# A change to a kernel

A Trainium2 kernel in raw Bass. Each change is traced through the code before it is run; then its result is given, and at the end why.

## The inputs

From the reference program:

~~~python
kernel_name = 'mk_gnn_preln_d2_gnn_r8_0a64fb'
~~~

The reference program's inputs, by name, type and shape:

~~~text
x: float32 [12500, 32]
src: int32 [212500]
dst: int32 [212500]
edge_attr_32: float32 [212500, 32]
edge_attr_4: float32 [212500, 4]
L0_gnn_weight: float32 [32, 32]
L0_gnn_bias: float32 [32]
L1_gnn_W1: float32 [32, 64]
L1_gnn_b1: float32 [64]
L1_gnn_W2: float32 [64, 256]
L1_gnn_b2: float32 [256]
L1_gnn_si_w0: float32 [8, 8]
L1_gnn_si_w1: float32 [8, 8]
~~~

## The kernel

This version passes the check below. Parts that the changes do not touch are left out, as marked.

~~~python
from contextlib import ExitStack
import numpy as np
import concourse.bass as bass
from concourse import mybir
ALU = mybir.AluOpType
ACT = mybir.ActivationFunctionType
F32 = mybir.dt.float32
BF16 = mybir.dt.bfloat16
I32 = mybir.dt.int32
AX = mybir.AxisListType.X
P = 128
N_NODES, N_EDGES = 12500, 212500
FEAT, HID, MUL = 32, 64, 8
BR = 4
BLOCK = P * BR
BLOCKS = -(-N_NODES // BLOCK)
NR = BLOCKS * BR
NODES = P * NR
BR_LOG, BLOCK_LOG = BR.bit_length() - 1, BLOCK.bit_length() - 1
TILES = 8
CHUNK = TILES * P
RING = 4
CHUNKS = -(-N_EDGES // (CHUNK * RING)) * RING
ITERS = CHUNKS // RING
WIN = 68
ACC_W = NODES + WIN
EARLY = 28
EARLY_ITERS = EARLY // RING
A_ITERS = EARLY // 2
A_UNITS = A_ITERS * (RING + 2)
REG_ITERS = ITERS - EARLY_ITERS
UNITS = ((0, 0), (0, 1), (1, 0), (0, 2), (0, 3), (1, 1))
LOOK = 1
FIRST_ROWS = 2
N_PARAMS = 8 + RING
EPS = 1e-5
ALPHA, C110, SI_SCALE = 0.25, 1.0 / np.sqrt(3.0), 1.0 / np.sqrt(float(MUL))
HB = 16
QUAD = 4
QUADS = HB // QUAD
HBATCH = CHUNKS * TILES // HB
TABLE_PARTS = 5
PART_BLOCKS = BLOCKS // TABLE_PARTS
EARLY_LINKS = 6
CENTRED = 4
MID_LINKS = 24
MW = 56
GROUP = 16
GROUP_LOG = GROUP.bit_length() - 1
GROUPS = -(-NODES // (P * GROUP))
MADE = TILES - 1
M_ALL = RING * (REG_ITERS - A_ITERS)
CLEAR = ACC_W // (REG_ITERS - A_ITERS)
CLEARED = CLEAR * (REG_ITERS - A_ITERS)
def gnn_program(nc, x_rows, src_all, src_chunks, src_rows, dst_all, dst_chunks, edge_t, sh_chunks,
                w_l0, b_l0, w1, b1, w2, skip_w, sel_a, sel_b, ident_in, out):
    assert EARLY % RING == 0 and REG_ITERS > A_ITERS + 1
    assert BLOCKS % TABLE_PARTS == 0
    assert CHUNKS % (2 * HB // TILES) == 0 and CHUNKS % 2 == 0
    with ExitStack() as ctx:
        def sb(name, shape, dt=F32):
            return ctx.enter_context(nc.sbuf_tensor(name, shape, dt))
        def sem(name):
            return ctx.enter_context(nc.semaphore(name))
        table1 = nc.dram_tensor("table1", [NODES, FEAT], F32).ap()
        table2 = nc.dram_tensor("table2", [NODES, FEAT], F32).ap()
        bounds = nc.dram_tensor("bounds", [2, CHUNKS], F32).ap()
        ps = ctx.enter_context(nc.psum_tensor("ps", [P, 8, 512], F32))
        W_BANK, R_BANK, H_BANK, S_BANK = 0, 2, 4, 6
        KEY_BANK = H_BANK + 1
# ... lines 71 to 78 left out
        dst_rel = sb("dst_rel", [P, CHUNKS * TILES])
        row_i = sb("row_i", [1, 3, CHUNKS], I32)
        mm_c = sb("mm_c", [CHUNKS // 2, 2, 2])
        iota_all = sb("iota_all", [P, P])
        part = sb("part", [P, 1])
        idx = sb("idx", [P, RING, TILES], I32)
        g = sb("g", [P, RING, TILES, FEAT + 1])
        sh = sb("sh", [P, RING, TILES, 4])
        onehot = sb("onehot", [P, 2, TILES, WIN])
        zero, one = sb("zero", [P, 1]), sb("one", [P, 1])
        dst_x = sb("dst_x", [P, TILES])
        ef = sb("ef", [P, CHUNK])
        hid = sb("hid", [P, 2, 512])
        q = sb("q", [P, 2, 2, 6, 4, MUL])
# ... lines 93 to 104 left out
        w2_s = sb("w2_s", [P, 4 * MUL * MUL])
        sel_a_s = sb("sel_a_s", [P, FEAT])
        sel_b_s = sb("sel_b_s", [96, FEAT])
        hist = acc_b[:, :].bitcast(BF16)
        T_ALL = CHUNKS * TILES
        o = 0
        dig_p = msg_b[:, :, :, :].rearrange("p b t k -> p (b t k)").bitcast(BF16)[:, 0:T_ALL]
        dig_r, o = hist[:, o:o + T_ALL], o + T_ALL
        oh_p, o = hist[:, o:o + 2 * P * HB].rearrange("p (b q j t) -> p b q j t", b=2, q=QUADS, t=QUAD), o + 2 * P * HB
        oh_r, o = hist[:, o:o + 2 * NR * HB].rearrange("p (b q j t) -> p b q j t", b=2, q=QUADS, t=QUAD), o + 2 * NR * HB
        zero_b, o = hist[:, o:o + P], o + P
        early_at = -(-o // 2)
        early = acc_b[:, early_at:early_at + EARLY * TILES * FEAT]
        assert early_at + EARLY * TILES * FEAT <= ACC_W
        iotas = prod_a[:, :, :, :].rearrange("p b t k -> p (b t k)").bitcast(BF16)
        iota_p = iotas[:, 0:P * QUAD].rearrange("p (j t) -> p j t", t=QUAD)
        iota_r = iotas[:, P * QUAD:(P + NR) * QUAD].rearrange("p (j t) -> p j t", t=QUAD)
        dst_i, src_i, src_p, src_b, src_r = (acc_a[:, k * T_ALL:(k + 1) * T_ALL].bitcast(I32) for k in range(5))
        flat_b = prod_b[:, :, :, :, :, :].rearrange("p h g t o i -> p (h g t o i)")
        dst_c = flat_b[0:CHUNKS // 2, 0:2 * CHUNK].bitcast(I32).rearrange("q (s e) -> q s e", s=2)
        early_src = ef[:, :].bitcast(I32)
        early_digit = flat_b[:, 0:CHUNK].bitcast(I32)
        early_sel = flat_b[:, CHUNK:CHUNK + TILES * NR].rearrange("p (t r) -> p t r", r=NR)
        early_p = hid[:, :, :].rearrange("p b e -> p (b e)")
        early_r_all = msg_b[:, :, :, :].rearrange("p b t k -> p (b t k)")
        early_r = early_r_all[:, 0:TILES * NR].rearrange("p (t r) -> p t r", r=NR)
        whole = acc_b[:, T_ALL // 2:T_ALL // 2 + GROUPS * GROUP * FEAT].rearrange("p (k w) -> p k w", k=GROUPS)
        assert T_ALL // 2 + GROUPS * GROUP * FEAT <= early_at
        flat_a = prod_a[:, :, :, :].rearrange("p b t k -> p (b t k)")
        o = GROUPS * P
        source = flat_a[:, 0:o].bitcast(BF16).rearrange("p (b k e) -> p b k e", b=2, e=P)
        chosen = flat_a[:, o:o + FEAT * GROUP].rearrange("p (f b) -> p f b", b=GROUP)
        o += FEAT * GROUP
        key = ps[:, KEY_BANK, 0:P].bitcast(I32)
        keys = flat_a[:, o:o + RING * P].bitcast(I32).rearrange("p (j e) -> p j e", e=P)
        assert o + RING * P <= 2 * TILES * P
        assert (P + NR) * QUAD <= 2 * o
        PIECE = GROUPS * GROUP * FEAT // A_ITERS
        assert PIECE * A_ITERS == GROUPS * GROUP * FEAT
        after_mid = 3 * BR * FEAT
        after_split = after_mid + GROUPS * GROUP * FEAT // 2
        flat_xc = xc[:, :, :].rearrange("p r f -> p (r f)")
        split = [split_s[:, 0, :, :], split_s[:, 1, :, :],
                 flat_xc[:, after_mid:after_split].bitcast(BF16).rearrange("p (k w) -> p k w", k=GROUPS)]
        bound = flat_xc[:, after_split:after_split + 2 * CHUNKS].rearrange("p (k c) -> p k c", k=2)
        assert after_split + 2 * CHUNKS <= NR * FEAT
        low_i = acc_a[:, 5 * T_ALL:5 * T_ALL + CHUNKS].bitcast(I32)
        flat_q = q[:, :, :, :, :, :].rearrange("p b h g t i -> p (b h g t i)")
        early_g = flat_q[:, 0:TILES * (FEAT + 1)].rearrange("p (t f) -> p t f", f=FEAT + 1)
        later_w = 2 * CHUNKS
        later = early_r_all[0:1, 0:2 * later_w].rearrange("a (b c) -> a b c", b=2)
        early_norm = flat_q[:, TILES * (FEAT + 1):TILES * (FEAT + 2)]
        early_mean = flat_q[:, TILES * (FEAT + 2):TILES * (FEAT + 3)]
        early_x = flat_q[:, TILES * (FEAT + 3):TILES * (2 * FEAT + 3)].rearrange("p (t f) -> p t f", f=FEAT)
        src_loaded, dst_loaded, dstc_loaded, x_loaded, par_loaded = (
            sem(n) for n in ("src_loaded", "dst_loaded", "dstc_loaded", "x_loaded", "par_loaded"))
        bounds_done, bounds_out, bounds_in = sem("bounds_done"), sem("bounds_out"), sem("bounds_in")
        iota_done = sem("iota_done")
        hist_ready, hist_used, degrees_done = sem("hist_ready"), sem("hist_used"), sem("degrees_done")
        dve_chain = sem("dve_chain")
        zero_made = sem("zero_made")
        means_made, rows_centred, rows_squared, variances_made = (
            sem(n) for n in ("means_made", "rows_centred", "rows_squared", "variances_made"))
        params_clear = sem("params_clear")
        zero_ready, acc_a_clear, weights_scaled = sem("zero_ready"), sem("acc_a_clear"), sem("weights_scaled")
        kept = sem("kept")
        early_src_in, early_digits = sem("early_src_in"), sem("early_digits")
        early_p_ready, early_norm_psum, early_g_ready = (
            sem("early_p_ready"), sem("early_norm_psum"), sem("early_g_ready"))
        table1_ready, table1_out = sem("table1_ready"), sem("table1_out")
        table2_ready, table2_out = sem("table2_ready"), sem("table2_out")
        idx_in = [sem(f"idx_in{j}") for j in range(RING)]
        sh_in = [sem(f"sh_in{j}") for j in range(RING)]
        ef_in = [sem(f"ef_in{j}") for j in range(RING)]
        gathered = [sem(f"gathered{j}") for j in range(RING)]
        onehot1_ready, seg1_done, added1 = sem("onehot1_ready"), sem("seg1_done"), sem("added1")
        squares1_made, joined1 = sem("squares1_made"), sem("joined1")
        mid_ready = sem("mid_ready")
        keys_in = [sem(f"keys_in{j}") for j in range(RING)]
# ... lines 184 to 203 left out
        def by_block(dram):
            return dram.rearrange("(b p r) f -> p b r f", p=P, r=BR)
        def blocks_of(tile):
            return tile[:, :, :].rearrange("p (b r) f -> p b r f", r=BR)
        def wait(eng, s, value):
            if not isinstance(value, int) or value > 0:
                eng.wait_ge(s, value)
        def over_iterations(eng, body):
            body(0)
            with eng.Fori(1, ITERS - 1) as i:
                body(i)
            body(ITERS - 1)
        def final_blocks(eng, c):
            return eng.value_load(row_i[0:1, 2, bass.ds(c, 1)], min_val=0, max_val=BLOCKS - 1)
        def next_block(eng, done, final, finish):
            with eng.If(final > eng.snap(done, min_val=0, max_val=BLOCKS)):
                finish(eng.snap(done, min_val=0, max_val=BLOCKS - 1))
                eng.reg_add(done, done, 1)
        def other_blocks(eng, done, finish):
            with eng.Fori(eng.snap(done, min_val=0, max_val=BLOCKS - 1), BLOCKS) as b:
                finish(nc.s_assert_within(b, min_val=0, max_val=BLOCKS - 1))
        def counter(eng, name):
            reg = eng.alloc_register(name)
            eng.reg_mov(reg, 0)
            return reg
        def ef_of(j):
            return ef[64 * (j % 2):64 * (j % 2) + 64, 512 * (j // 2):512 * (j // 2) + 512]
        def by_column(staged):
            return staged.rearrange("f (p r) -> f r p", r=BR)
        def block_rows(dram, b):
            return by_block(dram)[:, bass.ds(b, 1), :, :].rearrange("p b r f -> p (b r) f")
        def block_columns(tile, b):
            return tile[:, bass.ds(b * BR, BR), :]
        assert BLOCK <= CHUNK and 2 * BLOCK <= NR * FEAT
        staged1 = ef[0:FEAT + 1, 0:BLOCK]
        flat_hn = hn[:, :, :].rearrange("p r f -> p (r f)")
        staged2 = [flat_hn[:, 0:BLOCK], flat_hn[0:96, BLOCK:2 * BLOCK]]
        mid_ps = ps[:, W_BANK, 0:BR * (FEAT + 1)].rearrange("p (r f) -> p r f", f=FEAT + 1)
        fin_ps = ps[:, S_BANK, 256:256 + BR * FEAT].rearrange("p (r f) -> p r f", f=FEAT)
        GATH = 16 * TILES
        def taken(alone):
            return TILES - 1 if alone else TILES
        def landed1(i, alone):
            first_table = GATH * EARLY_ITERS
            if alone:
                return 16 * taken(True) * i + (first_table + GATH * A_ITERS - 16 * taken(True) * (A_ITERS - 1))
            return GATH * i + (first_table + GATH)
        def landed2(i):
            return GATH * i + (landed1(REG_ITERS - 1, True) + GATH)
        def number(i, j):
            return RING * i + (j - RING * A_ITERS)
        w_ps = [ps[:, W_BANK + 2 * b:W_BANK + 2 * b + 2, :].rearrange("p b (u w) -> p (b u) w", w=256)
                for b in range(2)]
        block = ctx.enter_context(nc.Block())
        @block.sync
        def _(sp):
# ... lines 260 to 277 left out
            def load0(i):
                for j in range(RING):
                    sp.wait_ge(gathered[j], GATH * (i + 1))
                    sp.dma_start(idx[:, j, :], load_from(src_chunks, RING * i + RING + j)).then_inc(idx_in[j], 16)
            def load_key(c, j):
                row = src_rows[c:c + 1, MADE * P:] if isinstance(c, int) else src_rows[bass.ds(c, 1), MADE * P:]
                sp.dma_start(keys[:, j, :], row.to_broadcast([P, P])).then_inc(keys_in[j], 16)
            def load1(i, alone):
                for j in range(RING):
                    sp.wait_ge(gathered[j], landed1(i, alone))
                    sp.dma_start(idx[:, j, :], load_from(src_chunks, RING * i + (EARLY + RING + j))).then_inc(idx_in[j], 16)
                    if alone:
                        sp.wait_ge(key_ready, number(i, j) + 1)
                        load_key(RING * i + (EARLY + RING + j), j)
            def load_from(dram, c):
                return dram[c] if isinstance(c, int) else dram[bass.ds(c, 1)].rearrange("a p k -> (a p) k")
            with sp.Fori(0, EARLY_ITERS - 1) as i:
                load0(i)
            sp.dma_start(early_src, src_rows[0:1, :].to_broadcast([P, CHUNK])).then_inc(early_src_in, 16)
            load0(EARLY_ITERS - 1)
            sp.wait_ge(bounds_done, 2)
# ... lines 299 to 325 left out
            def store(b):
                sp.wait_ge(out_ready, b + 1)
                sp.dma_start(block_rows(out, b), block_columns(xc, b)).then_inc(out_stored, 16)
# ... lines 329 to 344 left out
        def _(pool):
            pool.iota(iota_all[:, :], [[1, P]], base=0, channel_multiplier=0,
                      allow_small_or_imprecise_dtypes=True).then_inc(iota_done, 1)
            pool.iota(part[:, :], [[1, 1]], base=0, channel_multiplier=1,
                      allow_small_or_imprecise_dtypes=True).then_inc(iota_done, 1)
            def gather(i, table, iteration, free, tiles=TILES):
                for j in range(RING):
                    pool.wait_ge(idx_in[j], 16 * (iteration + 1))
                    free(RING * i + j, j)
                    pool.sem_inc(slots_opened, 1)
                    for t in range(tiles):
                        pool.indirect_dma_start(
                            out=g[:, j, t, 0:FEAT], out_offset=None, in_=table,
                            in_offset=bass.IndirectOffsetOnAxis(ap=idx[:, j, t:t + 1], axis=0),
                        ).then_inc(gathered[j], 16)
            def kept_four_before(c, j):
                wait(pool, kept, c - RING + 1)
            def used_in(first_unit, per_iteration, position):
                def free(i):
                    return lambda c, j: pool.wait_ge(
                        onehot1_ready, first_unit + per_iteration * i + position[j] + 3)
                return free
# ... lines 367 to 382 left out
        def _(act):
            def square_root(n):
                act.wait_ge(root_asked, n)
                act.activation(root[:, :], stat[:, 1, :], ACT.Sqrt).then_inc(root_given, 1)
            def keep(c):
                j = c % RING
                act.wait_ge(gathered[j], GATH * (c // RING + 1))
                act.activation(early[:, c * (TILES * FEAT):(c + 1) * (TILES * FEAT)].rearrange(
                    "p (t f) -> p t f", f=FEAT), g[:, j, :, 0:FEAT], ACT.Copy).then_inc(kept, 1)
            def row_means(n):
                for r in range(CENTRED * n, CENTRED * n + CENTRED):
                    ins = act.activation(hn[:, r, :], x[:, r, :], ACT.Copy, scale=-1.0 / FEAT,
                                         accum_out=stat[:, 0, r:r + 1])
                ins.then_inc(means_made, 1)
            def centred_rows(n):
                act.wait_ge(means_made, n + 1)
                for r in range(CENTRED * n, CENTRED * n + CENTRED):
                    ins = act.activation(xc[:, r, :], x[:, r, :], ACT.Identity, bias=stat[:, 0, r:r + 1])
                ins.then_inc(rows_centred, 1)
            def row_squares(n):
                act.wait_ge(rows_centred, n + 1)
                for r in range(CENTRED * n, CENTRED * n + CENTRED):
                    ins = act.activation(hn[:, r, :], xc[:, r, :], ACT.Square, accum_out=stat[:, 3, r:r + 1])
                ins.then_inc(rows_squared, 1)
# ... lines 407 to 429 left out
            def next_sources(e):
                act.wait_ge(early_digits, e + 1)
                row = src_rows[e + 1:e + 2, :] if isinstance(e, int) else src_rows[bass.ds(e + 1, 1), :]
                act.dma_start(early_src, row.to_broadcast([P, CHUNK])).then_inc(early_src_in, 16)
            def distances(c, b):
                for t in range(TILES):
                    ins = act.activation(onehot[:, b, t, :], iota_all[:, 0:WIN], ACT.Square, scale=-1.0,
                                         bias=dst_rel[:, bass.ds(c * TILES + t, 1)])
                return ins
            def ones_at_zero(b):
                here = onehot[:, b, :, :].rearrange("p t w -> p (t w)")
                return act.activation(here, here, ACT.Relu, scale=-1.0, bias=one[:, 0:1])
            def onehots_beside(i):
                for pos in range(len(UNITS)):
                    n = len(UNITS) * i + pos
                    nxt_i, nxt_pos = (i, pos + 1) if pos + 1 < len(UNITS) else (i + 1, 0)
                    nxt_early, nxt_k = UNITS[nxt_pos]
                    wait(act, joined1, n)
                    distances(2 * i + nxt_k if nxt_early else RING * nxt_i + (EARLY + nxt_k),
                              1 - pos % 2).then_inc(squares1_made, 1)
                    act.wait_ge(squares1_made, n + 1)
                    ones_at_zero(1 - pos % 2).then_inc(onehot1_ready, 1)
                    if nxt_early and not (isinstance(i, int) and 2 * i + nxt_k == EARLY - 1):
                        next_sources(2 * i + nxt_k)
# ... lines 454 to 460 left out
            def mid_block(b):
                for k in range(2):
                    act.wait_ge(root_asked, 2 * b + (2 + k))
                    act.activation(root[:, 0:BR], stat[:, 1, 0:BR], ACT.Sqrt).then_inc(root_given, 1)
                act.wait_ge(mid_go, b + 1)
                act.activation(acc_a[0:FEAT + 1, bass.ds(b * BLOCK, BLOCK)],
                               zero[0:FEAT + 1, :].to_broadcast([FEAT + 1, BLOCK]), ACT.Copy).then_inc(acc_a_clear, 1)
                act.wait_ge(table2_ready, b + 1)
                act.dma_start(block_rows(table2, b), block_columns(hn, b)).then_inc(table2_out, 16)
# ... lines 470 to 479 left out
            def onehots1(i, j):
                n = RING * i + (A_UNITS - RING * A_ITERS + j)
                act.wait_ge(joined1, n)
                distances(RING * i + (EARLY + j + 1), 1 - j % 2).then_inc(squares1_made, 1)
                act.wait_ge(squares1_made, n + 1)
                ones_at_zero(1 - j % 2).then_inc(onehot1_ready, 1)
            def beside_alone(i):
                for j in range(RING):
                    if not (isinstance(i, int) and j == RING - 1):
                        onehots1(i, j)
                    if j == LOOK:
                        next_block(act, blocks1, final_blocks(act, RING * i + (EARLY + LOOK)), mid_block)
                act.activation(acc_b[:, bass.ds((i - A_ITERS) * CLEAR, CLEAR)],
                               zero[:, :].to_broadcast([P, CLEAR]), ACT.Copy).then_inc(acc_b_clear, 1)
# ... lines 494 to 507 left out
            def relu(i, j, h):
                if isinstance(i, int) and i >= ITERS:
                    return
                act.wait_ge(hidden_psum, 2 * (RING * i + j) + h + 1)
                act.activation(hid[0:HID, h, :], ps[0:HID, H_BANK + h, :], ACT.Relu,
                               bias=b1_s[:, 0:1]).then_inc(hidden_ready, 1)
# ... lines 514 to 526 left out
            def onehots2(i, j):
                if isinstance(i, int) and i >= ITERS:
                    return
                c = RING * i + j
                wait(act, joined2, c - 1)
                distances(c, j % 2).then_inc(squares_made, 1)
                act.wait_ge(squares_made, c + 1)
                ones_at_zero(j % 2).then_inc(onehot2_ready, 1)
            def after(i, j, n):
                return i + (j + n) // RING, (j + n) % RING
# ... lines 537 to 542 left out
            def steps(i):
                for j in range(RING):
                    relu(*after(i, j, 1), 1)
                    coefs(*after(i, j, 1))
                    onehots2(*after(i, j, 1))
                    relu(*after(i, j, 2), 0)
# ... lines 549 to 555 left out
            def count(i):
                for b in range(2):
                    pe.wait_ge(hist_ready, 2 * i + b + 1)
                    for t in range(HB):
                        mm = pe.matmul(deg, oh_p[:, b, t // QUAD, :, t % QUAD],
                                       oh_r[:, b, t // QUAD, :, t % QUAD], start=False, stop=False,
                                       skip_group_check=True)
                    mm.then_inc(hist_used, 1)
# ... lines 564 to 567 left out
            def segment_sums(oh, lhs, j, b, done, layer):
                groups = [(lhs[0], 0, 0)] if layer == 0 else [(lhs[0], 0, 0), (lhs[1], 128, 1)]
                for rows, col, _ in groups:
                    for t in range(TILES):
                        r = rows(t)
                        m = r.shape[1]
                        mm = pe.matmul(ps[0:m, S_BANK + b, col:col + WIN], r, oh(t),
                                       start=(t == 0), stop=(t == TILES - 1))
                mm.then_inc(done, 1)
            def window_sums(c, lhs, j, b, done, layer):
                span = pe.value_load(row_i[0:1, 1, bass.ds(c, 1)], min_val=0, max_val=NODES)
                with pe.Fori(0, span + 1, WIN):
                    pe.reg_add(windows[layer], windows[layer], 1)
                    pe.wait_ge(opened[layer], pe.snap(windows[layer]))
                    segment_sums(lambda t: onehot[:, b, t, :], lhs, j, b, done, layer)
            def take(n, c, j, b, rows):
                pe.wait_ge(onehot1_ready, n + 1)
                wait(pe, added1, n - 1)
                window_sums(c, [rows], j, b, seg1_done, 0)
            def early_norms(e):
                pe.wait_ge(early_p_ready, e + 1)
                for t in range(TILES):
                    mm = pe.matmul(ps[:, W_BANK + t // 4, NR * (t % 4):NR * (t % 4 + 1)],
                                   early_p[:, P * t:P * (t + 1)], norm_src[:, :], start=True, stop=True)
                mm.then_inc(early_norm_psum, 1)
            def source_rows(m, b):
                if isinstance(m, int) and m >= M_ALL:
                    return
                pe.wait_ge(source_ready, m + 1)
                wait(pe, row_made, m - 1)
                for k in range(GROUPS):
                    for n in range(3):
                        mm = pe.matmul(ps[:, R_BANK + b, :], source[:, b, k, :], split[n][:, k, :],
                                       start=(k == 0 and n == 0), stop=(k == GROUPS - 1 and n == 2))
                mm.then_inc(rows_psum, 1)
            def beside_early(i, last=False):
                for pos, (is_early, k) in enumerate(UNITS):
                    n = len(UNITS) * i + pos
                    if last and pos == FIRST_ROWS:
                        source_rows(0, 0)
                    if is_early:
                        pe.wait_ge(early_g_ready, 2 * i + k + 1)
                        take(n, 2 * i + k, 0, pos % 2, lambda t: early_g[:, t, :])
                    else:
                        if UNITS[(pos + 1) % len(UNITS)][0]:
                            early_norms(2 * i + UNITS[pos + 1][1])
                        pe.wait_ge(gathered[k], landed1(i, False))
                        take(n, RING * i + (EARLY + k), k, pos % 2, lambda t: g[:, k, t, :])
            def alone(i):
                for j in range(RING):
                    source_rows(number(i, j) + 1, (j + 1) % 2)
                    pe.wait_ge(gathered[j], landed1(i, True))
                    pe.wait_ge(row_made, number(i, j) + 1)
                    take(RING * i + (A_UNITS - RING * A_ITERS + j), RING * i + (EARLY + j), j, j % 2,
                         lambda t: g[:, j, t, :])
                    if j == LOOK:
                        next_block(pe, blocks1, final_blocks(pe, RING * i + (EARLY + LOOK)), mid_block)
            blocks1 = counter(pe, "pe_blocks1")
            def mid_block(b):
                pe.wait_ge(mid_go, b + 1)
                for r in range(BR):
                    mm = pe.matmul(mid_ps[:, r, :], by_column(staged1)[:, r, :],
                                   w_l0_s[:, :], start=True, stop=True)
                mm.then_inc(mid_ready, 1)
# ... lines 632 to 649 left out
            def half(i, j, ahead):
                j, h = j + ahead // 2, ahead % 2
                return i + j // RING, j % RING, h
            def beyond(i, j, h):
                return isinstance(i, int) and i >= ITERS
# ... lines 655 to 667 left out
            def weights(i, j, h):
                if beyond(i, j, h):
                    return
                k = 2 * (RING * i + j) + h
                pe.wait_ge(hidden_ready, k + 1)
                wait(pe, weights_used, k - 1)
                for t in range(4):
                    mm = pe.matmul(w_ps[h][:, t, :], hid[:, h, P * t:P * t + P], w2_s[:, :], start=True, stop=True)
                mm.then_inc(weights_ready, 1)
            def messages_of(b):
                return [lambda t: prod_a[:, b, t, :], lambda t: msg_b[:, b, t, :]]
# ... lines 679 to 698 left out
            def out_block(b):
                pe.wait_ge(fin_go, b + 1)
                for r in range(BR):
                    pe.matmul(fin_ps[:, r, :], by_column(staged2[0])[:, r, :], sel_a_s[:, :],
                              start=True, stop=False)
                    mm = pe.matmul(fin_ps[:, r, :], by_column(staged2[1])[:, r, :], sel_b_s[:, :],
                                   start=False, stop=True)
                mm.then_inc(fin_ready, 1)
# ... lines 707 to 709 left out
        def _(dve):
# ... lines 711 to 718 left out
            def link(ins):
                chain[0] += 1
                ins.then_inc(dve_chain, 1)
                dve.wait_ge(dve_chain, chain[0])
            def rows(ap, n):
                return ap[:, :, None].to_broadcast([P, NR, n])
# ... lines 725 to 738 left out
            def centre(x, xc, hn, link=link, number=None):
                n = x.shape[1]
                total, v = stat[:, 0, 0:n], stat[:, 1, 0:n]
                link(dve.tensor_reduce(total, x, AX, ALU.add))
                link(dve.tensor_scalar(v, total, -1.0 / FEAT, None, ALU.mult))
                link(dve.tensor_tensor(xc, x, v[:, :, None].to_broadcast([P, n, FEAT]), ALU.add))
                link(dve.tensor_tensor(hn, xc, xc, ALU.mult))
                link(dve.tensor_reduce(total, hn, AX, ALU.add))
                link(dve.tensor_scalar(v, total, 1.0 / FEAT, EPS, ALU.mult, ALU.add))
                rsqrt(v, stat[:, 2, 0:n], link, number)
# ... lines 749 to 752 left out
            link(dve.memset(g[:, :, :, FEAT:FEAT + 1], 1.0))
            dve.wait_ge(iota_done, 2)
            for iota, m in ((iota_p, P), (iota_r, NR)):
                link(dve.tensor_copy(iota, iota_all[:, 0:m, None].to_broadcast([P, m, QUAD])))
            dve.wait_ge(src_loaded, 16)
            link(dve.tensor_scalar(src_p, src_i, BR_LOG, P - 1, ALU.logical_shift_right, ALU.bitwise_and))
# ... lines 759 to 765 left out
            for k in range(GROUPS):
                link(dve.tensor_scalar(first[:, k:k + 1], part[:, :], float(P * k), None, ALU.add))
            link(dve.tensor_copy(dig_p, src_p))
            link(dve.tensor_copy(dig_r, src_r))
            def count(i):
                for b in range(2):
                    n = 2 * i + b
                    wait(dve, hist_used, n - 1)
                    for iota, dig, oh, m in ((iota_p, dig_p, oh_p, P), (iota_r, dig_r, oh_r, NR)):
                        for k in range(QUADS):
                            ins = dve.tensor_tensor(
                                oh[:, b, k, :, :], iota,
                                dig[:, None, bass.ds(n * HB + k * QUAD, QUAD)].to_broadcast([P, m, QUAD]),
                                ALU.is_equal)
                    ins.then_inc(hist_ready, 1)
# ... lines 781 to 784 left out
            dve.wait_ge(variances_made, 1)
            link(dve.scalar_tensor_tensor(out=stat[:, 1, :], in0=ps[:, H_BANK, 0:NR], scalar=1.0, in1=stat[:, 3, :],
                                          op0=ALU.max, op1=ALU.mult))
            rsqrt(stat[:, 1, :], norm_src[:, :])
            for k in range(TABLE_PARTS):
                part_r = slice(k * PART_BLOCKS * BR, (k + 1) * PART_BLOCKS * BR)
                dve.scalar_tensor_tensor(
                    out=hn[:, part_r, :], in0=xc[:, part_r, :], scalar=0.0,
                    in1=norm_src[:, part_r, None].to_broadcast([P, PART_BLOCKS * BR, FEAT]),
                    op0=ALU.max, op1=ALU.mult).then_inc(table1_ready, 1)
            dve.memset(whole[:, GROUPS - 1, :], 0.0).then_inc(whole_clear, 1)
            dve.wait_ge(dstc_loaded, 16)
            dve.tensor_reduce(mm_c[:, 0, :], dst_c, AX, ALU.min).then_inc(bounds_done, 1)
            dve.tensor_reduce(mm_c[:, 1, :], dst_c, AX, ALU.max).then_inc(bounds_done, 1)
            dve.wait_ge(dst_loaded, 16)
            link(dve.tensor_copy(dst_rel[:, :], dst_i))
# ... lines 801 to 818 left out
            def make_onehot(c, b, done):
                dve.tensor_tensor(onehot[:, b, :, :], iota_all[:, None, 0:WIN].to_broadcast([P, TILES, WIN]),
                                  dst_rel[:, bass.ds(c * TILES, TILES)][:, :, None].to_broadcast([P, TILES, WIN]),
                                  ALU.is_equal).then_inc(done, 1)
            def add_sums(at, b, layer, done):
                if layer == 0:
                    parts = [(acc_a, FEAT + 1, 0)]
                else:
                    parts = [(acc_a, P, 0), (acc_b, MW, 128)]
                for acc, m, col in parts:
                    here = acc[0:m, bass.ds(at, WIN)]
                    ins = dve.tensor_tensor(here, here, ps[0:m, S_BANK + b, col:col + WIN], ALU.add)
                ins.then_inc(done, 1)
            def bounds_of(c):
                return (dve.value_load(row_i[0:1, 0, bass.ds(c, 1)], min_val=0, max_val=NODES - 1),
                        dve.value_load(row_i[0:1, 1, bass.ds(c, 1)], min_val=0, max_val=NODES))
            def wait_sums(layer):
                dve.reg_add(sums[layer], sums[layer], 1)
                dve.wait_ge((seg1_done, seg2_done)[layer], dve.snap(sums[layer]))
            def more_windows(c, b, base, span, layer):
                with dve.If(span > WIN - 1):
                    dve.reg_add(copied, copied, 1)
                    dve.tensor_copy(dst_x[:, :], dst_rel[:, bass.ds(c * TILES, TILES)]).then_inc(x_copied, 1)
                    with dve.Fori(WIN, span + 1, WIN) as off:
                        dve.wait_ge(x_copied, dve.snap(copied))
                        dve.reg_add(extra, extra, 1)
                        n = dve.snap(extra)
                        dve.tensor_scalar(dst_x[:, :], dst_x[:, :], -float(WIN), None, ALU.add).then_inc(x_shifted, 1)
                        dve.wait_ge(x_shifted, n)
                        dve.tensor_tensor(onehot[:, b, :, :], iota_all[:, None, 0:WIN].to_broadcast([P, TILES, WIN]),
                                          dst_x[:, :, None].to_broadcast([P, TILES, WIN]),
                                          ALU.is_equal).then_inc(opened[layer], 1)
# ... lines 851 to 854 left out
            def make_source(m, j, b, load):
                if isinstance(m, int) and m >= M_ALL:
                    return
                dve.wait_ge(keys_in[j], 16 * (load + 1))
                wait(dve, source_ready, m)
                dve.tensor_scalar(key, keys[:, j, :], GROUP_LOG, None, ALU.logical_shift_right).then_inc(key_ready, 1)
                dve.wait_ge(key_ready, m + 1)
                for k in range(0, GROUPS, 2):
                    n = min(2, GROUPS - k)
                    ins = dve.tensor_tensor(source[:, b, k:k + n, :], key[:, None, :].to_broadcast([P, n, P]),
                                            first[:, k:k + n, None].to_broadcast([P, n, P]), ALU.is_equal)
                ins.then_inc(source_ready, 1)
            def choose(m, c, j, b):
                if isinstance(m, int) and m >= M_ALL:
                    return
                dve.wait_ge(rows_psum, m + 1)
                dve.scalar_tensor_tensor(
                    out=chosen.rearrange("p f b -> p b f"),
                    in0=iota_all[:, 0:GROUP, None].to_broadcast([P, GROUP, FEAT]), scalar=low[:, bass.ds(c, 1)],
                    in1=ps[:, R_BANK + b, :].rearrange("p (b f) -> p b f", f=FEAT),
                    op0=ALU.is_equal, op1=ALU.mult).then_inc(chosen_ready, 1)
                dve.wait_ge(chosen_ready, m + 1)
                dve.tensor_reduce(g[:, j, MADE, 0:FEAT], chosen, AX, ALU.add).then_inc(row_made, 1)
            def next_rows(i, j):
                m = number(i, j)
                i1, j1 = i + (j + 1) // RING, (j + 1) % RING
                i2, j2 = i + (j + 2) // RING, (j + 2) % RING
                make_source(m + 2, j2, j % 2, i2 - A_ITERS)
                choose(m + 1, RING * i1 + (EARLY + j1), j1, (j + 1) % 2)
            def early_onehots(e):
                dve.wait_ge(early_src_in, 16 * (e + 1))
                dve.tensor_scalar(early_digit, early_src, BR_LOG, P - 1, ALU.logical_shift_right,
                                  ALU.bitwise_and).then_inc(early_digits, 1)
                dve.wait_ge(early_digits, e + 1)
                dve.tensor_scalar(early_p, early_digit, part[:, 0:1], None,
                                  ALU.is_equal).then_inc(early_p_ready, 1)
                dve.tensor_tensor(early_r, iota_all[:, None, 0:NR].to_broadcast([P, TILES, NR]),
                                  dig_r[:, bass.ds(e * TILES, TILES)][:, :, None].to_broadcast([P, TILES, NR]),
                                  ALU.is_equal).then_inc(early_r_ready, 1)
                dve.wait_ge(kept, EARLY)
                dve.tensor_copy(early_x, early[:, bass.ds(e * (TILES * FEAT), TILES * FEAT)].rearrange(
                    "p (t f) -> p t f", f=FEAT)).then_inc(early_chain, 1)
                dve.wait_ge(early_chain, EARLY_LINKS * e + 1)
                dve.tensor_reduce(early_mean, early_x, AX, ALU.add).then_inc(early_chain, 1)
                dve.wait_ge(early_chain, EARLY_LINKS * e + 2)
                dve.tensor_scalar(early_mean, early_mean, -1.0 / FEAT, None, ALU.mult).then_inc(early_chain, 1)
                dve.wait_ge(early_chain, EARLY_LINKS * e + 3)
                dve.tensor_tensor(early_x, early_x, early_mean[:, :, None].to_broadcast([P, TILES, FEAT]),
                                  ALU.add).then_inc(early_chain, 1)
            def early_rows(e):
                dve.wait_ge(early_norm_psum, e + 1)
                dve.wait_ge(early_r_ready, e + 1)
                for b in range(2):
                    half = slice(4 * b, 4 * b + 4)
                    ins = dve.tensor_tensor(early_sel[:, half, :], early_r[:, half, :],
                                            ps[:, W_BANK + b, 0:4 * NR].rearrange("p (t r) -> p t r", r=NR), ALU.mult)
                ins.then_inc(early_chain, 1)
                dve.wait_ge(early_chain, EARLY_LINKS * e + 5)
                dve.tensor_reduce(early_norm, early_sel, AX, ALU.add).then_inc(early_chain, 1)
                dve.wait_ge(early_chain, EARLY_LINKS * e + 6)
                dve.scalar_tensor_tensor(
                    out=early_g[:, :, 0:FEAT],
                    in0=early_x,
                    scalar=0.0, in1=early_norm[:, :, None].to_broadcast([P, TILES, FEAT]),
                    op0=ALU.max, op1=ALU.mult).then_inc(early_g_ready, 1)
            def take(n, c, b):
                base, span = bounds_of(c)
                wait_sums(0)
                wait(dve, added1, n)
                add_sums(base, b, 0, added1)
                more_windows(c, b, base, span, 0)
                dve.sem_inc(opened[0], 1)
                dve.sem_inc(joined1, 1)
            def split_piece(n):
                here = slice(n * PIECE, (n + 1) * PIECE) if isinstance(n, int) else bass.ds(n * PIECE, PIECE)
                full, high, middle, rest = (t.rearrange("p k w -> p (k w)")[:, here] for t in (whole, *split))
                dve.tensor_copy(high, full).then_inc(split_chain, 1)
                dve.wait_ge(split_chain, 3 * n + 1)
                dve.tensor_tensor(full, full, high, ALU.subtract).then_inc(split_chain, 1)
                dve.wait_ge(split_chain, 3 * n + 2)
                dve.sem_inc(split_step, 1)
# ... lines 936 to 940 left out
            def beside_early(i, last=False):
                for pos, (is_early, k) in enumerate(UNITS):
                    if last and pos == 0:
                        make_source(0, 0, 0, 0)
                        make_source(1, 1, 1, 0)
                    if last and pos == FIRST_ROWS + 1:
                        choose(0, RING * A_ITERS + EARLY, 0, 0)
                    nxt_i, nxt_pos = (i, pos + 1) if pos + 1 < len(UNITS) else (i + 1, 0)
                    nxt_early, nxt_k = UNITS[nxt_pos]
                    if nxt_early:
                        early_onehots(2 * i + nxt_k)
                    if is_early:
                        early_rows(2 * i + k)
                    take(len(UNITS) * i + pos, 2 * i + k if is_early else RING * i + (EARLY + k), pos % 2)
            def alone(i):
                for j in range(RING):
# ... lines 957 to 961 left out
                    if j == LOOK:
                        def block_of_sums(b):
                            dve.wait_ge(added1, n + 1)
                            dve.sem_inc(sums_there, 1)
                            mid_block(b)
                        next_block(dve, blocks1, final, block_of_sums)
            early_r_ready, early_chain = sem("early_r_ready"), sem("early_chain")
            blocks1 = counter(dve, "dve_blocks1")
            def mid_block(b):
                step = [0]
                def link(ins):
                    step[0] += 1
                    ins.then_inc(mid_chain, 1)
                    dve.wait_ge(mid_chain, b * MID_LINKS + step[0])
                dve.tensor_copy(staged1, acc_a[0:FEAT + 1, bass.ds(b * BLOCK, BLOCK)]).then_inc(mid_go, 1)
                x_b, hn_b = block_columns(x, b), block_columns(hn, b)
                xc_b, new_x, squares = (xc[:, k * BR:(k + 1) * BR, :] for k in range(3))
                v, y = stat[:, 1, 0:BR], stat[:, 3, 0:BR]
                dve.wait_ge(mid_ready, b + 1)
                link(dve.tensor_scalar(v, mid_ps[:, :, FEAT], 1.0, None, ALU.max))
                rsqrt(v, y, link, 2 * b + 2)
                link(dve.tensor_tensor(xc_b, mid_ps[:, :, 0:FEAT], y[:, :, None].to_broadcast([P, BR, FEAT]), ALU.mult))
                link(dve.tensor_tensor(xc_b, xc_b, b_l0_s[:, None, :].to_broadcast([P, BR, FEAT]), ALU.add))
                dve.scalar_tensor_tensor(out=new_x, in0=xc_b, scalar=0.0, in1=x_b, op0=ALU.max, op1=ALU.add)
                link(dve.scalar_tensor_tensor(out=x_b, in0=xc_b, scalar=0.0, in1=x_b, op0=ALU.max, op1=ALU.add))
                centre(new_x, xc_b, squares, link, 2 * b + 3)
                y = stat[:, 2, 0:BR, None].to_broadcast([P, BR, MUL])
                link(dve.scalar_tensor_tensor(out=hn_b[:, :, 0:MUL], in0=xc_b[:, :, 0:MUL], scalar=0.0, in1=y,
                                              op0=ALU.max, op1=ALU.mult))
                for m in range(3):
                    link(dve.scalar_tensor_tensor(
                        out=hn_b[:, :, MUL + MUL * m:MUL + MUL * m + MUL], in0=xc_b[:, :, MUL + m:FEAT:3],
                        scalar=0.0, in1=y, op0=ALU.max, op1=ALU.mult))
                dve.sem_inc(table2_ready, 1)
                assert step[0] == MID_LINKS, step[0]
            make_onehot(EARLY, 0, onehot1_ready)
            beside_early(0)
            dve.wait_ge(table1_out, 16 * TABLE_PARTS)
            dve.wait_ge(whole_in, 32)
            split_piece(0)
            with dve.Fori(1, A_ITERS - 1) as i:
                beside_early(i)
                split_piece(i)
            split_piece(A_ITERS - 1)
            beside_early(A_ITERS - 1, True)
            dve.wait_ge(par_loaded, 16 * N_PARAMS)
            with dve.Fori(A_ITERS, REG_ITERS - 1) as i:
                alone(i)
            alone(REG_ITERS - 1)
            dve.wait_ge(added1, CHUNKS)
            other_blocks(dve, blocks1, mid_block)
            link(dve.tensor_scalar(w2_s[:, 0:64], w2_s[:, 0:64], float(ALPHA * C110), None, ALU.mult))
            link(dve.tensor_scalar(w2_s[:, 64:256], w2_s[:, 64:256], float(ALPHA), None, ALU.mult))
            dve.tensor_scalar(sel_b_s[64:96, :], sel_b_s[64:96, :], float(SI_SCALE), None,
                              ALU.mult).then_inc(weights_scaled, 1)
            def d_coefs(i, j):
                c = RING * i + j
                b = j % 2
                dve.wait_ge(coefs_ready, c + 1)
                dve.tensor_tensor(vsh[:, :, :, :], g[:, j, :, MUL:FEAT].rearrange("p t (m i) -> p t i m", m=3),
                                  sh[:, j, :, None, 1:4].to_broadcast([P, TILES, MUL, 3]),
                                  ALU.mult).then_inc(vsh_ready, 1)
                dve.wait_ge(vsh_ready, c + 1)
                dve.tensor_reduce(q[:, b, :, 0, :, :], vsh[:, :, :, :].rearrange("p (h t) i m -> p h t i m", h=2),
                                  AX, ALU.add).then_inc(d_ready, 1)
            def products(c, j, h):
                k = 2 * c + h
# ... lines 1029 to 1033 left out
                dve.tensor_tensor(
                    here[:, 0:3, :, :, :].rearrange("p m t o i -> p m t (o i)"),
                    w[:, None, :, 128:192].to_broadcast([P, 3, 4, MUL * MUL]),
                    qt[:, 2:5, :, None, :].to_broadcast([P, 3, 4, MUL, MUL]), ALU.mult)
                dve.tensor_tensor(
                    here[:, 3, :, :, :],
                    w[:, :, 192:256].rearrange("p t (o i) -> p t o i", i=MUL),
                    qt[:, 5, :, None, :].to_broadcast([P, 4, MUL, MUL]), ALU.mult).then_inc(prodb_ready, 1)
                if h == 0:
                    dve.wait_ge(d_ready, c + 1)
                dve.tensor_tensor(
                    prod_a[:, b, 4 * h:4 * h + 4, :].rearrange("p t (g i o) -> p g t i o", g=2, o=MUL),
                    w[:, :, 0:128].rearrange("p t (g i o) -> p g t i o", g=2, o=MUL),
                    qt[:, 0:2, :, :, None].to_broadcast([P, 2, 4, MUL, MUL]), ALU.mult).then_inc(weights_used, 1)
                dve.wait_ge(prodb_ready, k + 1)
                dve.tensor_reduce(
                    msg_b[:, b, 4 * h:4 * h + 4, 0:32].rearrange("p t (g o) -> p g t o", o=MUL),
                    here, AX, ALU.add).then_inc(reduced, 1)
            def finish_messages(c, j):
                b = j % 2
                dve.wait_ge(reduced, 2 * c + 2)
                dve.tensor_tensor(
                    msg_b[:, b, :, 32:56].rearrange("p t (m o) -> p t m o", m=3),
                    msg_b[:, b, :, None, 24:32].to_broadcast([P, TILES, 3, MUL]),
                    sh[:, j, :, 1:4, None].to_broadcast([P, TILES, 3, MUL]), ALU.mult).then_inc(messages_ready, 1)
            def join_sums(c, b, base, span):
                wait_sums(1)
                wait(dve, added2, c)
                add_sums(base, b, 1, added2)
                more_windows(c, b, base, span, 1)
                dve.sem_inc(opened[1], 1)
                dve.sem_inc(joined2, 1)
# ... lines 1066 to 1090 left out
            def stage(b):
                dve.tensor_copy(staged2[0], acc_a[:, bass.ds(b * BLOCK, BLOCK)])
                dve.tensor_copy(staged2[1], acc_b[0:96, bass.ds(b * BLOCK, BLOCK)]).then_inc(fin_go, 1)
            def out_block(b):
                dve.wait_ge(fin_ready, b + 1)
                dve.tensor_tensor(block_columns(xc, b), block_columns(x, b), fin_ps, ALU.add).then_inc(out_ready, 1)
            d_coefs(0, 0)
            products(0, 0, 0)
# ... lines 1099 to 1103 left out
            def last_blocks(b):
                stage(b)
                out_block(b)
            other_blocks(dve, blocks2, last_blocks)
def selections():
    a = np.zeros((P, FEAT), np.float32)
    b = np.zeros((64, FEAT), np.float32)
    for o in range(MUL):
        a[o::MUL, o] = 1.0
        for m in range(3):
            b[m * MUL + o, MUL + 3 * o + m] = 1.0
            b[32 + m * MUL + o, MUL + 3 * o + m] = 1.0
    return a, b
def kernel(x, src, dst, edge_attr_32, edge_attr_4, L0_gnn_weight, L0_gnn_bias, L1_gnn_W1, L1_gnn_b1,
           L1_gnn_W2, L1_gnn_b2, L1_gnn_si_w0, L1_gnn_si_w1):
    import concourse.bacc as bacc
    from concourse.bass_utils import run_bass_kernel_spmd
    edges = CHUNKS * CHUNK
    pad = edges - N_EDGES
    xn = np.pad(np.asarray(x), ((0, NODES - N_NODES), (0, 0)))
    s = np.pad(np.asarray(src), (0, pad), constant_values=NODES - 1)
    d = np.pad(np.asarray(dst), (0, pad), constant_values=N_NODES)
    ea = np.pad(np.asarray(edge_attr_32), ((0, pad), (0, 0))).reshape(CHUNKS, CHUNK, FEAT).transpose(0, 2, 1)
    e4 = np.pad(np.asarray(edge_attr_4), ((0, pad), (0, 0))).reshape(CHUNKS, TILES, P, 4).transpose(0, 2, 1, 3)
    w0 = np.zeros((FEAT + 1, FEAT + 1), np.float32)
# ... lines 1129 to 1161 left out
    aps = {k: nc.dram_tensor(k, v.shape, mybir.dt.from_np(v.dtype), kind="ExternalInput").ap()
           for k, v in arrays.items()}
    out = nc.dram_tensor("out", (NODES, FEAT), F32, kind="ExternalOutput").ap()
# ... lines 1165 to 1168 left out
~~~

## The check

Each version is built for the chip and then run in the instruction-level simulator with its race detector on. The run must end, and the outputs must be finite and agree with the reference within bounds. A version can fail by a data race, a semaphore race, a deadlock, NaN or inf, wrong values, a read of memory that it has not written, or a refusal by the build. The simulator fills memory that was never written with NaN and refuses most reads of bytes that still belong to an earlier tile. The race detector takes semaphore waits and drains, with what follows from them, as order. Queue order serves between TensorE's matmuls and transposes, except in the row-tile case below; on another engine it does not order a compute instruction's write after an earlier compute instruction's read, whatever the distance. It also counts as data races, when nothing orders them, two engines on one PSUM bank and 32-partition quadrant, reads included; two matmuls from different row tiles of one tiling mode into one bank and quadrant; and two Pool instructions in which different Q7 cores both read or both write the same 16 partitions, the cores being counted from each operand's start partition. A wait on an engine's compute instruction covers its earlier compute instructions. Most reads of SBUF or PSUM bytes last written under another tensor's name are refused, padding included.

## Change 1, to the kernel above

~~~diff
--- before.py
+++ after.py
@@ -41,7 +41,7 @@
 HBATCH = CHUNKS * TILES // HB
 TABLE_PARTS = 5
 PART_BLOCKS = BLOCKS // TABLE_PARTS
-EARLY_LINKS = 6
+EARLY_LINKS = 5
 CENTRED = 4
 MID_LINKS = 24
 MW = 56
@@ -123,7 +123,7 @@
         flat_b = prod_b[:, :, :, :, :, :].rearrange("p h g t o i -> p (h g t o i)")
         dst_c = flat_b[0:CHUNKS // 2, 0:2 * CHUNK].bitcast(I32).rearrange("q (s e) -> q s e", s=2)
         early_src = ef[:, :].bitcast(I32)
-        early_digit = flat_b[:, 0:CHUNK].bitcast(I32)
+        early_digit = ps[:, W_BANK:W_BANK + 2, :].rearrange("p b e -> p (b e)").bitcast(I32)
         early_sel = flat_b[:, CHUNK:CHUNK + TILES * NR].rearrange("p (t r) -> p t r", r=NR)
         early_p = hid[:, :, :].rearrange("p b e -> p (b e)")
         early_r_all = msg_b[:, :, :, :].rearrange("p b t k -> p (b t k)")
@@ -136,6 +136,7 @@
         chosen = flat_a[:, o:o + FEAT * GROUP].rearrange("p (f b) -> p f b", b=GROUP)
         o += FEAT * GROUP
         key = ps[:, KEY_BANK, 0:P].bitcast(I32)
+        iota_r_ps = ps[:, KEY_BANK, P:P + NR]
         keys = flat_a[:, o:o + RING * P].bitcast(I32).rearrange("p (j e) -> p j e", e=P)
         assert o + RING * P <= 2 * TILES * P
         assert (P + NR) * QUAD <= 2 * o
@@ -153,13 +154,13 @@
         early_g = flat_q[:, 0:TILES * (FEAT + 1)].rearrange("p (t f) -> p t f", f=FEAT + 1)
         later_w = 2 * CHUNKS
         later = early_r_all[0:1, 0:2 * later_w].rearrange("a (b c) -> a b c", b=2)
-        early_norm = flat_q[:, TILES * (FEAT + 1):TILES * (FEAT + 2)]
-        early_mean = flat_q[:, TILES * (FEAT + 2):TILES * (FEAT + 3)]
+        early_norm = ps[:, KEY_BANK, 2 * P:2 * P + TILES]
+        early_mean = ps[:, KEY_BANK, 2 * P + TILES:2 * P + 2 * TILES]
         early_x = flat_q[:, TILES * (FEAT + 3):TILES * (2 * FEAT + 3)].rearrange("p (t f) -> p t f", f=FEAT)
         src_loaded, dst_loaded, dstc_loaded, x_loaded, par_loaded = (
             sem(n) for n in ("src_loaded", "dst_loaded", "dstc_loaded", "x_loaded", "par_loaded"))
         bounds_done, bounds_out, bounds_in = sem("bounds_done"), sem("bounds_out"), sem("bounds_in")
-        iota_done = sem("iota_done")
+        iota_done, iota_moved = sem("iota_done"), sem("iota_moved")
         hist_ready, hist_used, degrees_done = sem("hist_ready"), sem("hist_used"), sem("degrees_done")
         dve_chain = sem("dve_chain")
         zero_made = sem("zero_made")
@@ -888,18 +889,16 @@
                 dve.wait_ge(early_digits, e + 1)
                 dve.tensor_scalar(early_p, early_digit, part[:, 0:1], None,
                                   ALU.is_equal).then_inc(early_p_ready, 1)
-                dve.tensor_tensor(early_r, iota_all[:, None, 0:NR].to_broadcast([P, TILES, NR]),
+                dve.tensor_tensor(early_r, iota_r_ps[:, None, :].to_broadcast([P, TILES, NR]),
                                   dig_r[:, bass.ds(e * TILES, TILES)][:, :, None].to_broadcast([P, TILES, NR]),
                                   ALU.is_equal).then_inc(early_r_ready, 1)
                 dve.wait_ge(kept, EARLY)
-                dve.tensor_copy(early_x, early[:, bass.ds(e * (TILES * FEAT), TILES * FEAT)].rearrange(
-                    "p (t f) -> p t f", f=FEAT)).then_inc(early_chain, 1)
+                kept_rows = early[:, bass.ds(e * (TILES * FEAT), TILES * FEAT)].rearrange("p (t f) -> p t f", f=FEAT)
+                dve.tensor_reduce(early_mean, kept_rows, AX, ALU.add).then_inc(early_chain, 1)
                 dve.wait_ge(early_chain, EARLY_LINKS * e + 1)
-                dve.tensor_reduce(early_mean, early_x, AX, ALU.add).then_inc(early_chain, 1)
+                dve.tensor_scalar(early_mean, early_mean, -1.0 / FEAT, None, ALU.mult).then_inc(early_chain, 1)
                 dve.wait_ge(early_chain, EARLY_LINKS * e + 2)
-                dve.tensor_scalar(early_mean, early_mean, -1.0 / FEAT, None, ALU.mult).then_inc(early_chain, 1)
-                dve.wait_ge(early_chain, EARLY_LINKS * e + 3)
-                dve.tensor_tensor(early_x, early_x, early_mean[:, :, None].to_broadcast([P, TILES, FEAT]),
+                dve.tensor_tensor(early_x, kept_rows, early_mean[:, :, None].to_broadcast([P, TILES, FEAT]),
                                   ALU.add).then_inc(early_chain, 1)
             def early_rows(e):
                 dve.wait_ge(early_norm_psum, e + 1)
@@ -909,9 +908,9 @@
                     ins = dve.tensor_tensor(early_sel[:, half, :], early_r[:, half, :],
                                             ps[:, W_BANK + b, 0:4 * NR].rearrange("p (t r) -> p t r", r=NR), ALU.mult)
                 ins.then_inc(early_chain, 1)
+                dve.wait_ge(early_chain, EARLY_LINKS * e + 4)
+                dve.tensor_reduce(early_norm, early_sel, AX, ALU.add).then_inc(early_chain, 1)
                 dve.wait_ge(early_chain, EARLY_LINKS * e + 5)
-                dve.tensor_reduce(early_norm, early_sel, AX, ALU.add).then_inc(early_chain, 1)
-                dve.wait_ge(early_chain, EARLY_LINKS * e + 6)
                 dve.scalar_tensor_tensor(
                     out=early_g[:, :, 0:FEAT],
                     in0=early_x,
@@ -994,6 +993,8 @@
                         scalar=0.0, in1=y, op0=ALU.max, op1=ALU.mult))
                 dve.sem_inc(table2_ready, 1)
                 assert step[0] == MID_LINKS, step[0]
+            dve.tensor_copy(iota_r_ps, iota_all[:, 0:NR]).then_inc(iota_moved, 1)
+            dve.wait_ge(iota_moved, 1)
             make_onehot(EARLY, 0, onehot1_ready)
             beside_early(0)
             dve.wait_ge(table1_out, 16 * TABLE_PARTS)
~~~

### Trace

1. The diff, hunk by hunk:
   - `EARLY_LINKS` goes from 6 to 5 (semaphore `early_chain`).
   - `early_digit` moves from `flat_b` to PSUM banks 0 and 1, as int32 [128, 1024].
   - `iota_r_ps` is new: bank 5, columns 128 to 227.
   - `early_norm` and `early_mean` move from `flat_q` to bank 5, columns 256 to 263 and 264 to 271.
   - `iota_moved` is a new semaphore.
   - `early_onehots`: `early_r` reads `iota_r_ps`; the copy into `early_x` and one wait are removed; the reduce and the add read `kept_rows` directly.
   - `early_rows`: the wait numbers become +4 and +5.
   - A `tensor_copy` into `iota_r_ps` and a wait are added before `make_onehot(EARLY, 0, onehot1_ready)`.

2. Chain count. Per e, increments of `early_chain` are: reduce 1, scale 2, add 3, the second `early_sel` product 4, norm reduce 5. That is five, as `EARLY_LINKS` says. For e=0 the waits are 1, 2, then 4, 5. For e=14 the base is 70 and the waits are 71, 72, 74, 75. For e=27 the base is 135, the waits 136, 137, 139, 140. No wait asks for a value that is not yet issued. All increments come from the Vector engine's one in-order queue.

3. Is each result waited for before it is read? The scale of `early_mean` follows the +1 wait, the add follows the +2 wait. The add itself (value 3) has no wait of its own, but its reader, the final `scalar_tensor_tensor`, comes after the +4 and +5 waits, which cover it. `early_sel` is read by the reduce after +4, `early_norm` after +5. Each read has a covering wait.

4. The removed copy. It used to write `early_x` and be waited on. Now the first write of `early_x` in round e+1 is the add. Does it race with round e's final read of `early_x`? The add stands behind the waits on the reduce and the scale of round e+1, both issued after that read, and a wait covers earlier instructions. `early_mean` is rewritten in round e+1 after `early_rows(e)` waited 5e+5, which covers the add's read. `early_norm` of round e is read by the final op; its next write comes after the +4 wait of round e+1. All three reuses are ordered.

5. `early_digit` in banks 0 and 1, against TensorE. `early_norms(e)` writes `ps[:, W_BANK + t // 4, NR * (t % 4):...]`, columns 0 to 399 of the same two banks.
   - Write after read: the digit is read by the `early_p` compare, whose completion is `early_p_ready`. TensorE does `pe.wait_ge(early_p_ready, e + 1)` first, so both the digit write and its read are finished.
   - Next digit write: positions are (0,0),(0,1),(1,0),(0,2),(0,3),(1,1). At position 1 comes `early_onehots(2i)`, at 2 `early_rows(2i)`, at 4 `early_onehots(2i+1)`, at 5 `early_rows(2i+1)`. So digit e+1 always follows `early_rows(e)`, which has `dve.wait_ge(early_norm_psum, e + 1)`. For e=0, 1, 2 this runs digit 0, norms 0, rows 0, digit 1, norms 1, rows 1, then digit 2 at position 1 of the next iteration.
   - The Vector engine's own reads of banks 0 and 1 in `early_rows(e)` are covered by the chain wait +4 before digit e+1 is written.
   Between digit and norms the norm results are not needed, since rows e has already consumed them. No round overlaps another in these banks.

6. Does `early_norms` need data preserved in the bank? Every matmul has `start=True, stop=True`, so it overwrites its own columns; `early_rows` reads exactly columns 0 to 399. By the Trainium skill's PSUM page, Vector writes leave the written-bits alone; it is `start=True` on every one of these matmuls that keeps leftover digits from being accumulated.

7. Other users of banks 0 and 1. `source_rows` uses `R_BANK + b`, banks 2 and 3. `segment_sums` uses 6 and 7. `mid_ps` is bank 0, but its matmuls wait for `mid_go`, incremented by a Vector instruction in the later `alone` phase. `w_ps` belongs to layer 2. The printed ScalarE code of the early phase touches no PSUM. Its `next_sources` refill of `early_src` waits `early_digits`, which the digit write still increments.

8. Bank 5. Columns are `key` 0 to 127, `iota_r_ps` 128 to 227 (NR is 25 * 4 = 100), `early_norm` 256 to 263, `early_mean` 264 to 271; nothing overlaps. Which other engine enters bank 5? `relu` reads `H_BANK + h` and TensorE's hidden products write it in layer 2. The body of `hidden` is left out; the new accesses all end before the last `key` writes in `alone`, so whatever orders TensorE behind `key` also covers them. The degree counts are read at `ps[:, H_BANK, 0:NR]`, bank 4.

9. `iota_r_ps` initialisation. `dve.tensor_copy(iota_r_ps, iota_all[:, 0:NR])` runs once before `beside_early(0)`, followed by `dve.wait_ge(iota_moved, 1)`. `iota_all` is ready by `dve.wait_ge(iota_done, 2)`. The first reader is `early_onehots(0)`, at position 1. `key` is written in the last early iteration and later, to other columns, so the iota survives all 28 rounds. The tensor name is `ps` on both sides.

10. Operand legality. PSUM writes by VectorE need 4-byte dtypes: the digit is int32, the rest fp32. At most one tensor input may be in PSUM:
    - `early_r`: iota in PSUM, `dig_r` in SBUF.
    - centring add: `kept_rows` in SBUF, mean in PSUM.
    - `early_sel`: `early_r` in SBUF, norms in PSUM.
    - final op: `early_x` in SBUF, norm in PSUM.
    - `early_p`: digit in PSUM, `part` a pointer scalar in SBUF.
    The digit spans two contiguous banks in one Vector write. The one-bank limit is stated for a matmul; multi-bank Vector reads are allowed, and `products` reads `w_ps` pairs the same way. For a Vector write across banks the Trainium skill does not say. An int32 shift result in PSUM is already the form of `key`.

11. Values. Mean and centring are computed from the same `kept_rows` that the copy reproduced, in fp32; the result is the same. `dve.wait_ge(kept, EARLY)` still precedes the first read. Could the longer use of `early` meet the clearing of `acc_b` by ScalarE? That clearing is in `beside_alone`, behind `joined1` waits that follow every early `take`, whose Vector instructions come after the add.

12. Freed SBUF. `flat_b[:, 0:CHUNK]` held part of `dst_c` and no longer gets digits; the later writers are the layer-2 products. `early_sel` still overlaps `dst_c`'s second half, and the linked copy into `dst_rel` covers the bounds reductions that read it. The removed columns of `flat_q` have no printed reader, as `early_norm` and `early_mean` were their only names.

13. Weighing. No printed line gives a fault. The riskiest new access is the digit write over banks 0 and 1, shared with TensorE's norm matmuls. `pe.wait_ge(early_p_ready, e + 1)` and `dve.wait_ge(early_norm_psum, e + 1)` close it in both directions. What remains open is the two-bank Vector write and the left-out parts. The forecast is that the version passes.

Verdict before the run: it passes the check (chance of passing: 88 in 100).

### Result

The version passed the check. It also gave the right result on a Trainium2 chip.

## Why change 1 passed

A near version was refused by the build:

~~~text
AssertionError: tensor_scalar: the bit-vector op pair op0=logical_shift_right, op1=bitwise_and needs in0 and out of the same dtype, got in0 dt.int32 and out dt.int16 (the compiler back end: "TSP bitVec op cannot do cast, so input/output dtype must match")
  line 711, in gnn_program: @block.vector
  line 1000, in _: beside_early(0)
  line 951, in beside_early: early_onehots(2 * i + nxt_k)
  line 888, in early_onehots: dve.tensor_scalar(early_digit, early_src, BR_LOG, P - 1, ALU.logical_shift_right,
~~~

From that version to this one:

~~~diff
--- before.py
+++ after.py
@@ -8,5 +8,4 @@
 BF16 = mybir.dt.bfloat16
 I32 = mybir.dt.int32
-I16 = mybir.dt.int16
 AX = mybir.AxisListType.X
 P = 128
@@ -125,5 +124,5 @@
         dst_c = flat_b[0:CHUNKS // 2, 0:2 * CHUNK].bitcast(I32).rearrange("q (s e) -> q s e", s=2)
         early_src = ef[:, :].bitcast(I32)
-        early_digit = ps[:, H_BANK, :].bitcast(I16)
+        early_digit = ps[:, W_BANK:W_BANK + 2, :].rearrange("p b e -> p (b e)").bitcast(I32)
         early_sel = flat_b[:, CHUNK:CHUNK + TILES * NR].rearrange("p (t r) -> p t r", r=NR)
         early_p = hid[:, :, :].rearrange("p b e -> p (b e)")
~~~

The easiest place to break was the new home of `early_digit`. Its writer is `dve.tensor_scalar(early_digit, early_src, BR_LOG, P - 1, ALU.logical_shift_right, ALU.bitwise_and)`, with `early_src` read as int32. The build's message gives the rule: this bit-vector pair cannot cast, so in0 and out must share a dtype. The near version viewed `ps[:, H_BANK, :]` as `I16`, which fits 1024 digits in one 2 KiB bank, and was refused for int32 in and int16 out. The passing line, `ps[:, W_BANK:W_BANK + 2, :]...bitcast(I32)`, keeps int32 and pays 4096 bytes per partition, two banks. It also meets the skill's rule that VectorE writes PSUM in 4-byte dtypes.

Those two banks also take TensorE's norm matmuls, so the sharing must be ordered. `pe.wait_ge(early_p_ready, e + 1)` holds `early_norms(e)` until the digits are written and read. `dve.wait_ge(early_norm_psum, e + 1)` in `early_rows(e)` comes before the digits of round e + 1, and the wait for `EARLY_LINKS * e + 4` covers the Vector reads of the norms. Removing either wait was not run.

The five increments per round match `EARLY_LINKS = 5`, and each changed two-tensor instruction has only one tensor input in PSUM.

The trace in hindsight. The forecast was right. Step 5 decided it: it ordered digits and norms in banks 0 and 1 both ways; step 2's count of five chain increments, with waits 136, 137, 139 and 140 in the last round, holds on recount. No step's conclusion is false, but step 12 is loose where it says that `early_norm` and `early_mean` were the only names of the freed columns: `flat_q` is a view of `q`, so layer 2's `q` covers them too, after the early phase. Step 10 checked the 4-byte write rule and the digit's int32 form but did not name the equal-dtype rule that stopped the near version. Its open doubt, one Vector write across two banks, is settled for this kernel by the simulator and by the right result on the chip. Step 8 rested on the left-out body of `hidden` for TensorE's later use of bank 5, and step 10 pointed at the partly left-out `products`.

To carry over. When the output of a shift-and-mask `tensor_scalar` moves to PSUM, check that its dtype still equals the input's and is 4 bytes wide, then count the banks it fills and find the waits in both directions against the matmuls that write those banks.
